# A change to a kernel

A Trainium2 kernel in raw Bass. Each change is traced through the code before it is run; then its result is given, and at the end why.

## The inputs

From the reference program:

~~~python
kernel_name = 'mk_xattn_ffn_d1_seqx_r4_9c85bd'
~~~

The reference program's inputs, by name, type and shape:

~~~text
x: float32 [8, 512, 256]
ctx_1024: float32 [8, 512, 256]
L0_xattn_Wq: float32 [256, 256]
L0_xattn_Wkv: float32 [256, 512]
L0_xattn_Wo: float32 [256, 256]
L0_xattn_rel_bias: float32 [32, 16]
L0_ffn_gate_weight: float32 [32, 256]
L0_ffn_e_score_correction_bias: float32 [32]
L0_ffn_experts_gate_up: float32 [32, 256, 256]
L0_ffn_experts_down: float32 [32, 256, 128]
L0_ffn_shared_gate_w: float32 [256, 256]
L0_ffn_shared_up_w: float32 [256, 256]
L0_ffn_shared_down_w: float32 [256, 256]
~~~

## The kernel

This version passes the check below. Parts that the changes do not touch are left out, as marked.

~~~python
import numpy as np
import concourse.bass as bass
import concourse.mybir as mybir
from contextlib import ExitStack
F32 = mybir.dt.float32
BF16 = mybir.dt.bfloat16
I32 = mybir.dt.int32
U32 = mybir.dt.uint32
ALU = mybir.AluOpType
ACT = mybir.ActivationFunctionType
X = mybir.AxisListType.X
P = 128
B, S, E = 8, 512, 256
H, D = 16, 16
TB = S // P
# ... lines 16 to 25 left out
KQ = len(TERMS) * D
# ... lines 27 to 29 left out
VW = 32
CH = 2 * TB * 4
NS = H * TB
NE, TOPK, NG, TOPG, SCALE = 32, 6, 8, 4, 2.5
GS = NE // NG
FI, SI = 128, 256
REG = B * S + P
# ... lines 37 to 39 left out
NY = TOPK * B * S
SENT = -1e30
class Count:
    def __init__(self, sem, per=1, ahead=2):
        self.sem, self.per, self.ahead = sem, per, ahead
    def value(self, n, part=None):
        return (n + self.ahead) * self.per + (self.per if part is None else part)
def stand_alone(eng, passed):
    eng.sem_inc(passed, 1)
def build(nc, a, out):
    ctx = ExitStack()
    counts = []
    def sem(name):
        return ctx.enter_context(nc.semaphore(name))
    def count(name, per=1, ahead=2):
        c = Count(sem(name), per, ahead)
        counts.append(c)
        return c
    def dram(name, shape, dt):
        return nc.dram_tensor(name, shape, dt, kind="Internal").ap()
# ... lines 60 to 66 stand in the diff
            negmax=dram("negmax", [B, 3, NS, P], BF16),
            x1=dram("x1", [B, P, TB, E], F32),
            base=dram("base", [B, P, TB, E], F32),
            slots=dram("slots", [PADS + P, ROWW], F32),
            tiletab=dram("tiletab", [2, P, 2], I32),
            y=dram("y", [NY, E], F32),
        )
        passed = sem("passed")
        c1, c2 = project_counts(count, sem), attend_counts(count, sem)
        c3, c4, c5 = route_counts(count, sem), expert_counts(count, sem), combine_counts(count, sem)
        with ExitStack() as held:
            ident = held.enter_context(nc.sbuf_tensor("ident", [P, P], F32))
            identb = held.enter_context(nc.sbuf_tensor("identb", [P, P], BF16))
            with (
                nc.sbuf_tensor("near", [P, H, NEAR_W], F32) as near,
                nc.sbuf_tensor("qs", [P, 2, H, S], BF16) as qs,
                nc.sbuf_tensor("ks", [P, 2, H, S], BF16) as ks,
            ):
                tables_out, tables_in = sem("tables_out"), sem("tables_in")
                with (
                    nc.sbuf_tensor("ediag", [H, DIAG], F32) as ediag,
                    nc.sbuf_tensor("krows16", [KS - ROW_MAX, S], BF16) as krows16,
                    nc.sbuf_tensor("fparts", [H, 3, TB * S], BF16) as fparts,
                ):
                    prepare(nc, a, sc, counts, sem, ident, identb, ediag, krows16, fparts, tables_out)
                    project(nc, a, sc, c1, passed, ident, near, tables_out, tables_in, qs, ks, c2)
                attend(nc, a, sc, c2, passed, ident, identb, near, qs, ks)
            with nc.sbuf_tensor("tiles", [1, 2, 2 * P], I32) as tiles:
                with nc.sbuf_tensor("weights", [P, NE * WE], F32) as weights:
                    route(nc, a, sc, c3, passed, ident, tiles, weights, c4["weights"])
                    experts(nc, a, sc, c4, passed, ident, tiles, weights)
            combine(nc, a, sc, c5, out)
def prepare(nc, a, sc, counts, sem, ident, identb, ediag, krows16, fparts, tables_out):
    loaded, dve, pe, act = (sem("prep_" + n) for n in ("loaded", "dve", "pe", "act"))
    with (
        nc.sbuf_tensor("rel", [H, BUCKETS], F32) as rel,
        nc.sbuf_tensor("relmax", [H, 1], F32) as relmax,
        nc.sbuf_tensor("relT", [BUCKETS, H], F32) as relT,
        nc.sbuf_tensor("oh_diag", [BUCKETS, DIAG], F32) as oh_diag,
        nc.sbuf_tensor("oh_far", [BUCKETS, TB * S], F32) as oh_far,
        nc.sbuf_tensor("krows32", [KS - ROW_MAX, S], F32) as krows32,
        nc.sbuf_tensor("frest", [H, 2, TB * S], F32) as frest,
        nc.psum_tensor("pt", [BUCKETS, H], F32) as pt,
        nc.psum_tensor("pd", [H, 512], F32) as pd,
        nc.psum_tensor("pf", [H, TB * S], F32) as pf,
        nc.Block() as block,
    ):
        @block.sync
        def _(sp):
# ... lines 116 to 124 left out
            skewed = bass.AP(tensor=sc["diag"].tensor, offset=0, ap=[[P * (DIAG + P), H], [DIAG + P + 1, P], [1, DIAG]])
            sp.dma_start(skewed, ediag[:, :].rearrange("h (o i) -> h o i", o=1).to_broadcast([H, P, DIAG])).then_inc(tables_out, 16)
# ... lines 127 to 150 left out
            v.tensor_copy(krows16[:, :], krows32[:, :]).then_inc(dve, 1)
        @block.scalar
        def _(s):
            s.wait_ge(pe, 2)
            s.activation(ediag[:, :], pd[:, 0:DIAG], ACT.Exp).then_inc(act, 1)
        @block.tensor
        def _(t):
            t.wait_ge(dve, 3)
            t.transpose(pt[:, :], frest[:, 0, 0:BUCKETS], ident[0:H, 0:H]).then_inc(pe, 1)
            t.wait_ge(dve, 4)
            t.matmul(pd[:, 0:DIAG], relT[:, :], oh_diag[:, :], start=True, stop=True)
            for k in range(TB):
                last = t.matmul(pf[:, k * S:(k + 1) * S], relT[:, :], oh_far[:, k * S:(k + 1) * S], start=True, stop=True)
# ... lines 164 to 170 stand in the diff
        tp=count("pr_tp", 2), xnT=count("pr_xnT", 2), mm=count("pr_mm", 4), part1=count("pr_part1", 4),
        rest=count("pr_rest", 4), part2=count("pr_part2", 4), part3=count("pr_part3", 4),
        vmm=count("pr_vmm", 2), v=count("pr_v", 2),
    )
def project(nc, a, sc, c, passed, ident, near, tables_out, tables_in, qs, ks, c2):
    def pair(name, shape, dt=F32):
        return [es.enter_context(nc.sbuf_tensor(f"pr_{name}{u}", shape, dt)) for u in range(2)]
    with ExitStack() as es:
        wq = es.enter_context(nc.sbuf_tensor("wq", [P, EC, E], F32))
        wkv = es.enter_context(nc.sbuf_tensor("wkv", [P, EC, 2 * E], F32))
# ... lines 181 to 187 stand in the diff
        block = es.enter_context(nc.Block())
        x_rows = a["x"].rearrange("(b t p) e -> b p t e", b=B, t=TB)
        cT_cols = a["ctxT"].rearrange("(c p) (b s) -> b p c s", p=P, b=B)
        parts_d = sc["parts"].rearrange("b k (m p) t s -> b p (k m) (t s)", p=P)
        @block.sync
        def _(sp):
            def load_x(n, u):
                sp.dma_start(x[u][:, :, :], x_rows[bass.ds(n, 1)].rearrange("o p t e -> (o p) t e")).then_inc(c["x_in"][u].sem, 16)
            def load_c(n, u):
                sp.dma_start(cT[u][:, :, :], cT_cols[bass.ds(n, 1)].rearrange("o p c s -> (o p) c s")).then_inc(c["c_in"][u].sem, 16)
            def step(n, u, last):
                if not last:
                    sp.wait_ge(c["xn"].sem, c["xn"].value(n))
                    load_x(n + 2, u)
                sp.wait_ge(c["part3"].sem, c["part3"].value(n))
# ... lines 203 to 210 stand in the diff
            sp.dma_start(wq[:, :, :], a["wq"].rearrange("(c p) e -> p c e", p=P)).then_inc(c["weights"], 16)
            sp.dma_start(wkv[:, :, :], a["wkv"].rearrange("(c p) e -> p c e", p=P)).then_inc(c["weights"], 16)
            load_c(0, 0)
            load_x(1, 1)
            load_c(1, 1)
            sp.wait_ge(tables_out, 80)
            sp.dma_start(near[:, :, :], sc["diag"][:, :, P - 1:P - 1 + NEAR_W].rearrange("h k j -> k h j")).then_inc(tables_in, 16)
            with sp.Fori(0, B // 2 - 1) as it:
                for u in range(2):
# ... lines 220 to 227 stand in the diff
                sp.dma_start(qs[ROW_FAR:KS, u, :, :], sc["far"].rearrange("p k h s -> (p k) h s")).then_inc(c2["rows"], 16)
            sp.wait_ge(tables_in, 16)
            for u in range(2):
                sp.wait_ge(c["parts_out"][u].sem, c["parts_out"][u].value(B // 2 - 1))
# ... lines 232 to 243 stand in the diff
                g.tensor_scalar(var[u][:, :], mv[u][:, :, 1], EPS, None, ALU.add).then_inc(c["rstd"].sem, 1)
                g.wait_ge(c["rstd"].sem, c["rstd"].value(n, 1))
                g.tensor_tensor(rstd[u][:, :], var[u][:, :], half[:, :], ALU.pow).then_inc(c["rstd"].sem, 1)
            with g.Fori(0, B // 2) as it:
                for u in range(2):
                    body(it * 2 + u, u)
        @block.vector
        def _(v):
            def stats(n, u, it):
                v.wait_ge(c["x_in"][u].sem, c["x_in"][u].value(it))
                v.wait_ge(c["rstd"].sem, c["rstd"].value(n - 2))
                v.wait_ge(c["xn"].sem, c["xn"].value(n - 2))
                for t in range(TB):
                    v.bn_stats(st[u][:, t, :], x[u][:, t, :]).then_inc(c["stats"].sem, 1)
                v.wait_ge(c["stats"].sem, c["stats"].value(n, TB))
                stand_alone(v, passed)
                for t in range(TB):
                    v.bn_aggr(mv[u][:, t, :], st[u][:, t, :]).then_inc(c["stats"].sem, 1)
            def normalise(n, u):
                v.wait_ge(c["rstd"].sem, c["rstd"].value(n))
                v.wait_ge(c["tp"].sem, c["tp"].value(n - 2))
                for t in range(TB):
                    v.tensor_scalar(xn[u][:, t, :], x[u][:, t, :], mv[u][:, t, 0:1], rstd[u][:, t:t + 1],
                                    ALU.subtract, ALU.mult).then_inc(c["xn"].sem, 1)
            def split(n, u, it, last):
                v.wait_ge(c["parts_out"][u].sem, c["parts_out"][u].value(it - 1))
                for w in range(4 + 1):
                    if w < 4:
                        v.wait_ge(c["part1"].sem, c["part1"].value(n, w + 1))
                        v.wait_ge(c["part3"].sem, c["part3"].value(n, w - 1))
                        v.tensor_sub(rest[w % 2][:, :], qk[w][:, :], parts[u][:, w, 0, :]).then_inc(c["rest"].sem, 1)
                    if w >= 1:
                        v.wait_ge(c["part2"].sem, c["part2"].value(n, w))
# ... lines 277 to 283 stand in the diff
                if not last:
                    stats(n + 1, 1 - u, it + u)
                split(n, u, it, last)
            with v.Fori(0, B // 2 - 1) as it:
                for u in range(2):
                    body(it * 2 + u, u, it, False)
            body(B - 2, 0, B // 2 - 1, False)
            body(B - 1, 1, B // 2 - 1, True)
        @block.scalar
        def _(s):
            def xnT_out(n, u):
                for i in range(EC):
                    s.wait_ge(c["tp"].sem, c["tp"].value(n, i + 1))
                    s.wait_ge(c["mm"].sem, c["mm"].value(n - 2, 2))
                    s.copy(xnT[u][:, i, :], tp[i][:, :]).then_inc(c["xnT"].sem, 1)
            def body(n, u, it, last):
                s.wait_ge(c["parts_out"][u].sem, c["parts_out"][u].value(it - 1))
                for w in range(4 + 1):
                    if w < 4:
                        s.wait_ge(c["mm"].sem, c["mm"].value(n, w + 1))
                        s.copy(parts[u][:, w, 0, :], qk[w][:, :]).then_inc(c["part1"].sem, 1)
                    if w >= 1:
                        s.wait_ge(c["rest"].sem, c["rest"].value(n, w))
                        s.copy(parts[u][:, w - 1, 1, :], rest[(w - 1) % 2][:, :]).then_inc(c["part2"].sem, 1)
# ... lines 308 to 318 stand in the diff
                    body(it * 2 + u, u, it, False)
            body(B - 2, 0, B // 2 - 1, False)
            body(B - 1, 1, B // 2 - 1, True)
        @block.tensor
        def _(t_):
            def transposes(n, u):
                for i in range(EC):
                    t_.wait_ge(c["xn"].sem, c["xn"].value(n))
                    t_.wait_ge(c["xnT"].sem, c["xnT"].value(n - 1, i + 1))
                    for t in range(TB):
                        last = t_.transpose(tp[i][:, t * P:(t + 1) * P], xn[u][:, t, i * P:(i + 1) * P], ident[:, :])
                    last.then_inc(c["tp"].sem, 1)
            def body(n, u, it, last):
                for w in range(4):
# ... lines 333 to 337 left out
                    t_.wait_ge(c["rest"].sem, c["rest"].value(n - 1, w + 1))
# ... lines 339 to 343 left out
                for k2 in range(2):
                    t_.wait_ge(c["v"].sem, c["v"].value(n - 1, k2 + 1))
                    for k in range(2):
                        kb = 2 * k2 + k
                        for i in range(EC):
                            mm = t_.matmul(vp[k2][:, k, :], cT[u][:, i, kb * P:(kb + 1) * P], wkv[:, i, E:2 * E],
                                           start=(i == 0), stop=(i == EC - 1))
                    mm.then_inc(c["vmm"].sem, 1)
                if not last:
                    transposes(n + 1, 1 - u)
            t_.wait_ge(c["weights"], 32)
            transposes(0, 0)
            with t_.Fori(0, B // 2 - 1) as it:
                for u in range(2):
                    body(it * 2 + u, u, it, False)
            body(B - 2, 0, B // 2 - 1, False)
            body(B - 1, 1, B // 2 - 1, True)
def attend_counts(count, sem):
    return dict(
# ... lines 363 to 369 stand in the diff
        onp=count("at_onp", EC), onT=count("at_onT", EC), wo=count("at_wo", 2), x1=count("at_x1", 2),
    )
NH2 = NS // 2
def score_tiles(k, first):
    if not first:
        return [(1, 2 * k), (1, 2 * k + 1)]
    if k < CH // 4:
        return [(0, NH2 + 4 * k + i) for i in range(4)]
    if k < CH // 2:
        return [(1, 4 * (k - CH // 4) + i) for i in range(4)]
    return [(1, 2 * k), (1, 2 * k + 1)]
AT_MAX, AT_MAX_BACK = CH // 2 - 1, CH // 2 + 1
def second_half_at(first):
    return (CH // 4, CH // 4 + 1, CH // 4 + 2) if first else (0, 2, 3)
AT_O_LAST, AT_ON0, AT_ON1, AT_WO0, AT_WO1 = 4, 6, 8, 10, 11
AT_O = [12, 20, 28]
def load_stacks(sp, sc, qs, ks, loaded, n, odd, half):
    heads = slice(H // 2 * half, H // 2 * (half + 1))
    for i, (qi, ki) in enumerate(TERMS):
        for k, dst, part in ((0, qs, qi), (1, ks, ki)):
            src = sc["parts"][bass.ds(n, 1), k, heads.start * D:heads.stop * D, part, :].rearrange("o (h d) s -> (o d) h s", d=D)
            sp.dma_start(dst[i * D:(i + 1) * D, odd, heads, :], src).then_inc(loaded[half].sem, 16)
def near_range(kb):
    lo, hi = kb * P + NEAR_LO, kb * P + NEAR_LO + NEAR_W
    return max(lo, 0), min(hi, S), max(lo, 0) - lo
def attend(nc, a, sc, c, passed, ident, identb, near, qs, ks):
    with ExitStack() as es:
        def sb(name, shape, dt=F32):
            return es.enter_context(nc.sbuf_tensor("at_" + name, shape, dt))
# ... lines 399 to 405 stand in the diff
        on = sb("on", [P, TB, E])
        onT = sb("onT", [P, EC, S])
        res, x1 = sb("res", [P, TB, E]), sb("x1", [P, TB, E])
        nm, nmr, nmb, nmT = sb("nm", [P, NS]), sb("nmr", [P, 2, NS]), sb("nmb", [P, 3, NS], BF16), sb("nmT", [NH2, 2, 3, P], BF16)
        sp_ = [ps(f"s{i}", [P, S]) for i in range(3)]
        st_ = [ps(f"st{i}", [P, S]) for i in range(3)]
        op = ps("o", [P, S])
        mp = ps("m", [P, TB, P])
        mpb = mp[:, :, :].rearrange("p a b -> p (a b)").bitcast(BF16)
        block = es.enter_context(nc.Block())
        x_rows = a["x"].rearrange("(b t p) e -> b p t e", b=B, t=TB)
        @block.sync
        def _(sp):
            def stacks(n, odd, half):
                load_stacks(sp, sc, qs, ks, c["stack"], n, odd, half)
            def maxima(n, odd, i):
                sp.wait_ge(c["nmT"].sem, c["nmT"].value(n, i + 1))
                sp.dma_start(sc["negmax"][bass.ds(n, 1), :, NH2 * i:NH2 * (i + 1)].rearrange("o t c q -> (o c) t q"),
                             nmT[:, i, :, :]).then_inc(c["nm_out"][i].sem, 16)
# ... lines 425 to 433 stand in the diff
            def residual(n):
                sp.wait_ge(c["x1"].sem, c["x1"].value(n - 1))
                sp.dma_start(res[:, :, :], x_rows[bass.ds(n, 1)].rearrange("o p t e -> (o p) t e")).then_inc(c["res"].sem, 16)
            def batch(n, odd, first, last, before_last=False):
                maxima(n, odd, 1)
                if not last:
                    sp.wait_ge(c["st"].sem, c["st"].value(n - 1))
                    stacks(n + 1, 1 - odd, 1)
                if not first:
# ... lines 443 to 459 stand in the diff
            with sp.Fori(0, B // 2 - 2) as it:
                for u in range(2):
                    batch(it * 2 + (1 + u), 1 - u, False, False)
            batch(B - 3, 1, False, False)
            batch(B - 2, 0, False, False, True)
            batch(B - 1, 1, False, True)
            store(B - 1)
            sp.wait_ge(c["x1_out"].sem, c["x1_out"].value(B - 1))
        @block.vector
        def _(v):
            def row_max(n, j):
                v.wait_ge(c["s"].sem, c["s"].value(n, j + 1))
                if j == 0:
# ... lines 473 to 487 left out
            def normalise(n, g):
                v.wait_ge(c["op"].sem, c["op"].value(n, g + 1))
                heads = mp[:, :, :].rearrange("p t (h w) -> p t h w", w=VW)
                v.wait_ge(c["on"].sem, c["on"].value(n, g))
                v.reciprocal(rc[:, :, :], heads[:, :, :, D]).then_inc(c["rc"].sem, 1)
                v.wait_ge(c["rc"].sem, c["rc"].value(n, g + 1))
                v.wait_ge(c["onp"].sem, c["onp"].value(n - 1))
                v.tensor_tensor(on[:, :, 4 * g * D:4 * (g + 1) * D].rearrange("p t (h d) -> p t h d", d=D), heads[:, :, :, 0:D],
                                rc[:, :, :].rearrange("p t (h o) -> p t h o", o=1).to_broadcast([P, TB, 4, D]), ALU.mult).then_inc(c["on"].sem, 1)
# ... lines 497 to 503 left out
            def batch(n, first, last):
                for k in range(CH):
# ... lines 506 to 514 left out
                    if not first and k in (AT_WO0, AT_WO1):
                        add_residual(n - 1, (AT_WO0, AT_WO1).index(k))
                    if k - 1 in AT_O:
                        normalise(n, AT_O.index(k - 1))
# ... lines 519 to 524 left out
            batch(B - 1, False, True)
            normalise(B - 1, 3)
            for i in range(2):
                add_residual(B - 1, i)
        @block.scalar
        def _(s):
            def exp(n, k):
                s.wait_ge(c["pv"].sem, c["pv"].value(n, (k - 4) // 2 + 1))
                for j in range(2):
                    m = 2 * k + j
                    s.wait_ge(c["st"].sem, c["st"].value(n, m + 1))
                    s.activation(pr[k % 4][:, j, :], st_[m % 3][:, :], ACT.Exp).then_inc(c["ex"].sem, 1)
            def o_out(n, g):
# ... lines 538 to 543 stand in the diff
                s.copy(onT[:, i, :], mp[:, :, :].rearrange("p a b -> p (a b)")).then_inc(c["onT"].sem, 1)
            def nmT_out(n, i):
                s.wait_ge(c["nmp"].sem, c["nmp"].value(n, i + 1))
                s.wait_ge(c["nm_out"][i].sem, c["nm_out"][i].value(n - 1))
                s.copy(nmT[:, i, :, :].rearrange("c t q -> c (t q)"), mpb[0:NH2, 0:3 * P]).then_inc(c["nmT"].sem, 1)
            def batch(n, first, last):
# ... lines 550 to 564 stand in the diff
                batch(n, False, False)
            batch(B - 1, False, True)
            o_out(B - 1, 3)
            for i in range(EC):
                onT_out(B - 1, i)
        @block.gpsimd
        def _(g_):
            def batch(n):
                for k in range(CH):
                    g, kb, two = k // 8, k // 2 % TB, k % 2
                    lo, hi, at = near_range(kb)
                    h = 4 * g + 2 * two
# ... lines 577 to 582 stand in the diff
        def _(t):
            def scores(n, odd, j):
                h, qb = j // TB, j % TB
                if j == 0 or j >= 3:
                    t.wait_ge(c["mx"].sem, c["mx"].value(n, max(j - 2, 0)))
                if j in (0, NH2):
                    stack = c["stack"][j // NH2]
                    t.wait_ge(stack.sem, stack.value(n))
                t.matmul(sp_[j % 3][:, :], qs[0:KQ, odd, h, qb * P:(qb + 1) * P], ks[0:KQ, odd, h, :], start=True, stop=True).then_inc(c["s"].sem, 1)
            def chunk(n, odd, k, between):
                g, kb, two = k // 8, k // 2 % TB, k % 2
                if k in (0, CH // 2):
                    nm_in = c["nm_in"][k // (CH // 2)]
                    t.wait_ge(nm_in.sem, nm_in.value(n))
                for j in range(2):
                    h = 4 * g + 2 * two + j
                    if j:
                        between()
                    m = 2 * k + j
                    if m == 0 or m >= 3:
                        t.wait_ge(c["ex"].sem, c["ex"].value(n, max(m - 2, 0)))
                    t.matmul(st_[m % 3][:, :], ks[0:KS, odd, h, kb * P:(kb + 1) * P], qs[0:KS, odd, h, :],
                             start=True, stop=True).then_inc(c["st"].sem, 1)
            def values(n, i):
# ... lines 607 to 613 stand in the diff
                    last = t.matmul(op[32 * hh:32 * hh + VW, :], vt[:, kb, 4 * g + hh, :], pr[k % 4][:, hh % 2, :],
                                    start=(kb == 0), stop=(kb == TB - 1))
                last.then_inc(c["pv"].sem, 1)
            def o_back(n, g, misc_free):
                t.wait_ge(c["o"].sem, c["o"].value(n, g + 1))
                misc_free()
                for q in range(TB):
                    last = t.transpose(mp[:, q, :], o_sb[g % 2][:, q * P:(q + 1) * P], ident[:, :])
                last.then_inc(c["op"].sem, 1)
            def on_back(n, i):
                if i == 0:
                    t.wait_ge(c["on"].sem, c["on"].value(n))
                else:
# ... lines 627 to 648 left out
            def batch(n, odd, first, last):
                for k in range(CH):
                    todo = [] if last else score_tiles(k, first)
                    def one():
                        if todo:
                            ahead, j = todo.pop(0)
                            scores(n + ahead, (odd + ahead) % 2, j)
                    chunk(n, odd, k, one)
                    one()
                    if k == 1 and not first:
                        values(n - 1, CH // 2 - 1)
# ... lines 660 to 666 left out
                    if not first:
# ... lines 668 to 670 left out
                        if k in (AT_ON0, AT_ON1):
                            on_back(n - 1, (AT_ON0, AT_ON1).index(k))
                        if k in (AT_WO0, AT_WO1):
                            project_out(n - 1, (AT_WO0, AT_WO1).index(k))
                    if k == AT_MAX_BACK and not last:
                        maxima_back(n + 1, 0, lambda: t.wait_ge(c["on"].sem, c["on"].value(n, 1)))
                    if k in AT_O:
                        g = AT_O.index(k)
# ... lines 679 to 698 left out
            values(B - 1, CH // 2 - 1)
# ... lines 700 to 704 left out
def route_counts(count, sem):
    return dict(
        once=sem("rt_once"), init=sem("rt_init"), end=sem("rt_end"), pads=sem("rt_pads"), padrow=sem("rt_padrow"),
        tab=sem("rt_tab"), tiles=sem("rt_tiles"), dummy=sem("rt_dummy"),
        x_in=[count(f"rt_x_in{u}", 16) for u in range(2)], base_in=[count(f"rt_base_in{u}", 16) for u in range(2)], base_out=[count(f"rt_base_out{u}", 16) for u in range(2)],
        scat=[count(f"rt_scat{u}", 16 * TB * TOPK, 0) for u in range(2)],
        stats=count("rt_stats", 8), rstd=count("rt_rstd", 2), xn=count("rt_xn", TB), tp=count("rt_tp", 2),
        xT=count("rt_xT", 2), lg=count("rt_lg"), ex=count("rt_ex"), r=count("rt_r", R_STEPS),
        cnt=count("rt_cnt"), up=count("rt_up", TB), silu=count("rt_silu", TB), h=count("rt_h", TB),
        ht=count("rt_ht", TB), hT=count("rt_hT", TB), dn=count("rt_dn", TB), base=count("rt_base", TB), rows=count("rt_rows", TB),
    )
R_STEPS = 46
def route(nc, a, sc, c, passed, ident, tiles, weights, weights_in):
    with ExitStack() as es:
        def sb(name, shape, dt=F32):
            return es.enter_context(nc.sbuf_tensor("rt_" + name, shape, dt))
        def pair(name, shape, dt=F32):
            return [sb(f"{name}{u}", shape, dt) for u in range(2)]
        def ps(name, shape, dt=F32):
            return es.enter_context(nc.psum_tensor("rt_" + name, shape, dt))
        gate, wsh, wsd = sb("gate", [P, EC, NE]), sb("wsh", [P, EC, 2 * SI]), sb("wsd", [P, SI // P, E])
        ebias, earlier, regions = sb("ebias", [P, NE]), sb("earlier", [P, NG, NG]), sb("regions", [P, NE])
        before, ones = sb("before", [P, P], BF16), sb("ones", [P, P], BF16)
        before32, half = sb("before32", [P, P]), sb("half", [P, TB])
        x, xn, rows, xT = pair("x", [P, TB, E]), pair("xn", [P, TB, E]), pair("rows", [P, TB, TOPK, ROWW]), pair("xT", [P, EC, S])
        st, mv, var, rstd = pair("st", [P, TB, 6]), pair("mv", [P, TB, 2]), pair("var", [P, TB]), pair("rstd", [P, TB])
        base = pair("base", [P, TB, E])
        slots = pair("slots", [P, TB, TOPK], U32)
        ex, sig, sfc = sb("ex", [P, TB, NE]), sb("sig", [P, TB, NE]), sb("sfc", [P, TB, NE])
        gmax, gcmp, geq, rank = sb("gmax", [P, TB, NG]), sb("gcmp", [P, TB, NG, NG]), sb("geq", [P, TB, NG, NG]), sb("rank", [P, TB, NG])
        cand, left, top = sb("cand", [P, TB, NE + 8]), sb("left", [P, TB, NE + 8]), sb("top", [P, TB, 8])
        sel, selb, wgt = sb("sel", [P, TB, NE]), sb("selb", [P, TB, NE], BF16), sb("wgt", [P, TB, NE])
        wsum, winv = sb("wsum", [P, TB]), sb("winv", [P, TB])
        cnt, key, ktop = sb("cnt", [P, TB + 1, NE]), sb("key", [P, TB, NE]), sb("ktop", [P, TB, 8])
        hit, dst = sb("hit", [P, TB, TOPK, NE]), sb("dst", [P, TB, TOPK], I32)
        sg, h, hT = pair("sg", [P, SI]), pair("h", [P, SI]), pair("hT", [P, SI // P, P])
        padrow, padidx = sb("padrow", [P, ROWW]), sb("padidx", [P, NE], I32)
        ends, starts, ntile = sb("ends", [P, NE]), sb("starts", [P, NE]), sb("ntile", [P, NE])
        nti, zero = sb("nti", [P, NE], I32), sb("zero", [P, NE])
        index, ind, ind2 = sb("index", [P, 2]), sb("ind", [P, 2, NE]), sb("ind2", [P, 2, NE])
        num, start, tab_i = sb("num", [P, 2]), sb("start", [P, 2]), sb("tab_i", [P, 2, 2], I32)
        tp = [ps(f"tp{i}", [P, S]) for i in range(EC)]
# ... lines 747 to 759 left out
        def pad(eng, experts):
            with eng.Fori(experts.start // 4, experts.stop // 4) as e4:
                for e in range(4):
                    at = eng.value_load(padidx[0:1, bass.ds(e4 * 4 + e, 1)], min_val=0, max_val=PADS - P)
                    eng.dma_start(sc["slots"][bass.ds(at, P), :], padrow[:, :]).then_inc(c["pads"], 16)
        @block.sync
        def _(sp):
            def load(n, u):
                sp.dma_start(x[u][:, :, :], sc["x1"][bass.ds(n, 1)].rearrange("o p t e -> (o p) t e")).then_inc(c["x_in"][u].sem, 16)
# ... lines 769 to 773 left out
            def load_base(n, u):
                sp.dma_start(base[u][:, :, :], sc["x1"][bass.ds(n, 1)].rearrange("o p t e -> (o p) t e")).then_inc(c["base_in"][u].sem, 16)
            def store_base(n, u, it):
                sp.wait_ge(c["base"].sem, c["base"].value(n))
                sp.dma_start(sc["base"][bass.ds(n, 1)].rearrange("o p t e -> (o p) t e"), base[u][:, :, :]).then_inc(c["base_out"][u].sem, 16)
            def body(n, u, it, first, last):
# ... lines 780 to 787 left out
                part = bass.ds(n * (NE // B * WE), NE // B * WE)
                sp.dma_start(weights[:, part], a["experts"][:, part]).then_inc(weights_in, 16)
# ... lines 790 to 807 left out
        def _(g):
            init = c["init"]
            g.memset(half[:, :], -0.5).then_inc(init, 1)
            g.memset(ones[:, :], 1.0).then_inc(init, 1)
# ... lines 812 to 818 left out
            g.iota(index[:, :], [[1, 2]], base=0, channel_multiplier=2, allow_small_or_imprecise_dtypes=True).then_inc(init, 1)
            g.wait_ge(init, 10)
            g.memset(padrow[:, E + 1:E + 2].bitcast(I32), 1 << 20).then_inc(c["padrow"], 1)
            def norm(n, u):
# ... lines 823 to 826 left out
                g.tensor_tensor(rstd[u][:, :], var[u][:, :], half[:, :], ALU.pow).then_inc(c["rstd"].sem, 1)
            def body(n, u, it, first, last):
# ... lines 829 to 831 left out
                for t in range(TB):
                    for j in range(TOPK):
                        g.indirect_dma_start(sc["slots"], bass.IndirectOffsetOnAxis(ap=slots[u][:, t, j:j + 1], axis=0),
# ... lines 835 to 843 left out
        def _(v):
# ... lines 845 to 847 left out
            def stats(n, u, it):
                v.wait_ge(c["x_in"][u].sem, c["x_in"][u].value(it))
                v.wait_ge(c["xn"].sem, c["xn"].value(n - 2))
                for t in range(TB):
                    v.bn_stats(st[u][:, t, :], x[u][:, t, :]).then_inc(c["stats"].sem, 1)
                v.wait_ge(c["stats"].sem, c["stats"].value(n, TB))
                stand_alone(v, passed)
                for t in range(TB):
                    v.bn_aggr(mv[u][:, t, :], st[u][:, t, :]).then_inc(c["stats"].sem, 1)
# ... lines 857 to 872 left out
            def choose(n, u, it, between):
# ... lines 874 to 931 left out
                step(lambda: v.tensor_tensor(hit[:, :, :, :], hit[:, :, :, :],
                                             wgt[:, :, :].rearrange("p t (o e) -> p t o e", o=1).to_broadcast([P, TB, TOPK, NE]), ALU.mult),
                     lambda: v.tensor_scalar(dst[:, :, :], dst[:, :, :], float(S * TOPK), None, ALU.add))
# ... lines 935 to 962 left out
            v.tensor_scalar(num[:, :], index[:, :], 0.5, None, ALU.mult).then_inc(c["init"], 1)
# ... lines 964 to 971 left out
            step(lambda: v.tensor_tensor(ind[:, :, :], i3(index[:, :]), e3(ends[:, :]), ALU.is_ge))
# ... lines 973 to 976 left out
            step(lambda: v.tensor_sub(start[:, :], index[:, :], start[:, :]))
# ... lines 978 to 987 left out
        def _(s):
            def xT_out(n, u):
                for i in range(EC):
                    s.wait_ge(c["tp"].sem, c["tp"].value(n, i + 1))
                    s.wait_ge(c["up"].sem, c["up"].value(n - 2))
                    s.copy(xT[u][:, i, :], tp[i][:, :]).then_inc(c["xT"].sem, 1)
            def copy_rows(n, u, it, t):
# ... lines 995 to 998 left out
                s.copy(rows[u][:, t, :, 0:E], xn[u][:, t:t + 1, :].to_broadcast([P, TOPK, E])).then_inc(c["rows"].sem, 1)
            def shared(n, t):
# ... lines 1001 to 1004 left out
                if t:
                    s.wait_ge(c["ht"].sem, c["ht"].value(n, t))
                    s.wait_ge(c["dn"].sem, c["dn"].value(n, t - 2))
                    s.copy(hT[(t - 1) % 2][:, :, :], hp[:, 0:SI // P, :]).then_inc(c["hT"].sem, 1)
# ... lines 1009 to 1026 left out
        def _(t_):
# ... lines 1028 to 1059 left out
            def counts(n):
# ... lines 1061 to 1063 left out
                t_.matmul(lp[:, 2, :, :].rearrange("p t e -> p (t e)"), ones[:, :], flat, start=True, stop=True).then_inc(c["cnt"].sem, 1)
# ... lines 1065 to 1095 left out
XR = 16
YR = 8
WE = (EC * 2 * FI) + E
def expert_counts(count, sem):
    def each(name, per=1, ahead=2, ring=2):
        return [count(f"ex_{name}{u}", per, ahead) for u in range(ring)]
    return dict(
        weights=sem("ex_weights"), x_in=each("x_in", 16, ring=XR), y_out=each("y_out", 16, 0, YR),
# ... lines 1104 to 1106 left out
def experts(nc, a, sc, c, passed, ident, tiles, weights):
    with ExitStack() as es:
# ... lines 1109 to 1137 left out
        def entry(eng, which, n, top):
            return eng.value_load(tiles[0:1, which, bass.ds(n, 1)], min_val=0, max_val=top)
        @block.sync
        def _(sp):
            def load(n, u):
                sp.dma_start(x[u][:, :], sc["slots"][bass.ds(entry(sp, 0, n, PADS), P), :]).then_inc(c["x_in"][u].sem, 16)
# ... lines 1144 to 1151 left out
        def _(g):
            def body(u, it, at, first, last):
                g.wait_ge(step("y", u).sem, at("y", u))
                stand_alone(g, passed)
                g.indirect_dma_start(sc["y"], bass.IndirectOffsetOnAxis(ap=x[u][:, E + 1:E + 2].bitcast(U32), axis=0),
# ... lines 1157 to 1161 left out
        def _(s):
            def hT_out(v, at, first):
# ... lines 1164 to 1166 left out
                s.copy(hT[v % 2][:, :], hp[v % 2][:, 0:P]).then_inc(step("hT", v).sem, 1)
            def xT_out(v, at):
                s.wait_ge(step("tp", v).sem, at("tp", v))
                s.copy(xT[v % 2][:, :, :], tp_[v % 2]).then_inc(step("xT", v).sem, 1)
# ... lines 1171 to 1198 left out
        def _(t):
# ... lines 1200 to 1206 left out
            def down(v, at, w, first):
# ... lines 1208 to 1210 left out
                t.matmul(dp[v % 2][:, 0:E], hT[v % 2][:, :], weights[:, bass.ds(w + EC * 2 * FI, E)],
# ... lines 1212 to 1216 left out
            def body(u, it, at, first, last):
                held[u] = weights_of(it * U + u)
                t.wait_ge(step("xT", u).sem, at("xT", u))
                for i in range(EC):
                    mm = t.matmul(up[u % 2][:, 0:2 * FI], xT[u % 2][:, i, :],
                                  weights[:, bass.ds(held[u] + i * 2 * FI, 2 * FI)], start=(i == 0), stop=(i == EC - 1))
# ... lines 1223 to 1233 left out
            t.wait_ge(c["weights"], 16 * B)
# ... lines 1235 to 1241 left out
def combine_counts(count, sem):
    def each(name):
        return [count(f"co_{name}{u}", 16) for u in range(CR)]
    return dict(base_in=each("base_in"), y_in=each("y_in"), yp_in=each("yp_in"), out=each("out"),
                add=count("co_add", TOPK), addp=count("co_addp", TOPK))
def combine(nc, a, sc, c, out):
    U = CR
    with ExitStack() as es:
# ... lines 1250 to 1255 left out
        def _(sp):
            def load(it, u):
                n = it * U + u
                for k, tiles in ((c["y_in"], slice(0, CV)), (c["yp_in"], slice(CV, TB))):
                    sp.dma_start(y[u][:, tiles, :, :].rearrange("p t j e -> p t (j e)"),
                                 y_rows[bass.ds(n, 1), :, tiles].rearrange("o p t e -> (o p) t e")).then_inc(k[u].sem, 16)
            def load_base(it, u):
                sp.dma_start(acc[u][:, :, :], sc["base"][bass.ds(it * U + u, 1)].rearrange("o p t e -> (o p) t e")).then_inc(c["base_in"][u].sem, 16)
# ... lines 1264 to 1272 left out
        def _(s):
            with s.Fori(0, B // U) as it:
                for u in range(U):
                    for k in (c["add"], c["addp"]):
                        s.wait_ge(k.sem, k.value(it * U + u))
                    s.dma_start(out_rows[bass.ds(it * U + u, 1)].rearrange("o p t e -> (o p) t e"), acc[u][:, :, :]).then_inc(c["out"][u].sem, 16)
# ... lines 1279 to 1296 left out
def shape_constants():
    bucket = np.searchsorted(BUCKET_STARTS, np.arange(S), side="right") - 1
# ... lines 1299 to 1301 left out
    u = np.arange(S)[None, :] - P * np.arange(TB)[:, None]
    far = np.where(u < NEAR_LO, BUCKETS - 1, np.where(u >= NEAR_LO + NEAR_W, BUCKETS // 2 - 1, -1)).reshape(-1)
    onehot_far = (far[None, :] == np.arange(BUCKETS)[:, None]).astype(np.float32)
    blocks = (np.arange(S)[None, :] // P == np.arange(TB)[:, None]).astype(np.float32)
    krows = np.concatenate([np.ones((3, S), np.float32), blocks, blocks, blocks])
    g = np.arange(NG)
    return dict(
        eye=np.eye(P, dtype=np.float32), onehot_diag=onehot_diag, onehot_far=onehot_far, krows=krows,
        before=np.triu(np.ones((P, P), np.float32), 1),
        earlier=np.broadcast_to((g[None, :] < g[:, None]).astype(np.float32).reshape(1, -1), (P, NG * NG)).copy(),
        regions=np.broadcast_to(np.arange(NE, dtype=np.float32)[None, :] * REG, (P, NE)).copy(),
    )
def arrays_of(i):
# ... lines 1315 to 1318 left out
    return dict(
        x=t(n("x").reshape(B * S, E)), ctxT=t(n("ctx_1024").reshape(B * S, E).T),
# ... lines 1321 to 1329 left out
def kernel(**inputs):
# ... lines 1331 to 1335 left out
    out = nc.dram_tensor("out", (B * S, E), F32, kind="ExternalOutput").ap()
    build(nc, a, out)
    r = run_bass_kernel_spmd(nc, [{"in_" + k: v for k, v in arrays.items()}], core_ids=[0])
    return r.results[0]["out"].reshape(B, S, E)
~~~

## The check

Each version is built for the chip and then run in the instruction-level simulator with its race detector on. The run must end, and the outputs must be finite and agree with the reference within bounds. A version can fail by a data race, a semaphore race, a deadlock, NaN or inf, wrong values, a read of memory that it has not written, or a refusal by the build. The simulator fills memory that was never written with NaN and refuses most reads of bytes that still belong to an earlier tile.

## Change 1, to the kernel above

~~~diff
--- before.py
+++ after.py
@@ -60,7 +60,7 @@
     with ctx:
         sc = dict(
             parts=dram("parts", [B, 2, E, 3, S], BF16),
-            v=dram("v", [B, P, TB, H, VW], F32),
+            v=dram("v", [B, P, H // 4, TB, 4 * D], F32),
             diag=dram("diag", [H, P, DIAG + P], F32),
             krows=dram("krows", [KS - ROW_MAX, S], BF16),
             far=dram("far", [3, TB, H, S], BF16),
@@ -164,7 +164,7 @@
             last.then_inc(pe, 1)
 def project_counts(count, sem):
     return dict(
-        weights=sem("pr_weights"), ones=sem("pr_ones"),
+        weights=sem("pr_weights"), half=sem("pr_half"),
         x_in=[count(f"pr_x_in{u}", 16) for u in range(2)], c_in=[count(f"pr_c_in{u}", 16) for u in range(2)],
         parts_out=[count(f"pr_parts_out{u}", 16) for u in range(2)], v_out=[count(f"pr_v_out{u}", 16) for u in range(2)],
         stats=count("pr_stats", 8), rstd=count("pr_rstd", 2), xn=count("pr_xn", TB),
@@ -181,7 +181,7 @@
         half = es.enter_context(nc.sbuf_tensor("half", [P, TB], F32))
         x, xn, xnT, cT = pair("x", [P, TB, E]), pair("xn", [P, TB, E]), pair("xnT", [P, EC, S]), pair("cT", [P, EC, S])
         st, mv, var, rstd = pair("st", [P, TB, 6]), pair("mv", [P, TB, 2]), pair("var", [P, TB]), pair("rstd", [P, TB])
-        parts, vt, rest = pair("parts", [P, 4, 3, S], BF16), pair("vt", [P, TB, H, VW]), pair("rest", [P, S])
+        parts, vt, rest = pair("parts", [P, 4, 3, S], BF16), pair("vt", [P, H // 4, TB, 4 * D]), pair("rest", [P, S])
         tp = [es.enter_context(nc.psum_tensor(f"pr_tp{i}", [P, S], F32)) for i in range(EC)]
         qk = [es.enter_context(nc.psum_tensor(f"pr_qk{i}", [P, S], F32)) for i in range(4)]
         vp = [es.enter_context(nc.psum_tensor(f"pr_vp{i}", [P, 2, E], F32)) for i in range(2)]
@@ -203,8 +203,7 @@
                 sp.dma_start(parts_d[bass.ds(n, 1)].rearrange("o p w s -> (o p) w s"),
                              parts[u][:, :, :, :].rearrange("p w t s -> p w (t s)")).then_inc(c["parts_out"][u].sem, 16)
                 sp.wait_ge(c["v"].sem, c["v"].value(n))
-                sp.dma_start(sc["v"][bass.ds(n, 1)].rearrange("o p k h w -> (o p) (k h w)"),
-                             vt[u][:, :, :, :].rearrange("p k h w -> p (k h w)")).then_inc(c["v_out"][u].sem, 16)
+                sp.dma_start(sc["v"][bass.ds(n, 1)].rearrange("o p g k w -> (o p) g k w"), vt[u][:, :, :, :]).then_inc(c["v_out"][u].sem, 16)
                 if not last:
                     load_c(n + 2, u)
             load_x(0, 0)
@@ -220,8 +219,7 @@
                     step(it * 2 + u, u, False)
             step(B - 2, 0, True)
             sp.wait_ge(c["parts_out"][0].sem, c["parts_out"][0].value(0))
-            for half in range(2):
-                load_stacks(sp, sc, qs, ks, c2["stack"], 0, 0, half)
+            load_stacks(sp, sc, qs, ks, c2["stack"], 0, 0, 0)
             step(B - 1, 1, True)
             for u in range(2):
                 sp.dma_start(ks[ROW_MAX:KS, u, :, :], sc["krows"].rearrange("r (o s) -> r o s", o=1).to_broadcast([KS - ROW_MAX, H, S])).then_inc(c2["rows"], 16)
@@ -232,12 +230,8 @@
                 sp.wait_ge(c["v_out"][u].sem, c["v_out"][u].value(B // 2 - 1))
         @block.gpsimd
         def _(g):
-            for u in range(2):
-                g.memset(vt[u][:, :, :, :], 0.0).then_inc(c["ones"], 1)
-            g.memset(half[:, :], -0.5).then_inc(c["ones"], 1)
-            g.wait_ge(c["ones"], 3)
-            for u in range(2):
-                g.memset(vt[u][:, :, :, D:D + 1], 1.0).then_inc(c["ones"], 1)
+            g.memset(half[:, :], -0.5).then_inc(c["half"], 1)
+            g.wait_ge(c["half"], 1)
             def body(n, u):
                 g.wait_ge(c["stats"].sem, c["stats"].value(n))
                 stand_alone(g, passed)
@@ -277,7 +271,6 @@
                         v.tensor_sub(parts[u][:, w - 1, 2, :], rest[(w - 1) % 2][:, :], parts[u][:, w - 1, 1, :]).then_inc(c["part3"].sem, 1)
                     if w == 2 and not last:
                         normalise(n + 1, 1 - u)
-            v.wait_ge(c["ones"], 5)
             stats(0, 0, 0)
             normalise(0, 0)
             def body(n, u, it, last):
@@ -308,11 +301,10 @@
                 s.wait_ge(c["v_out"][u].sem, c["v_out"][u].value(it - 1))
                 for i in range(2):
                     s.wait_ge(c["vmm"].sem, c["vmm"].value(n, i + 1))
-                    s.copy(vt[u][:, 2 * i:2 * i + 2, :, 0:D],
-                           vp[i][:, :, :].rearrange("p k (h d) -> p k h d", h=H)).then_inc(c["v"].sem, 1)
+                    s.copy(vt[u][:, :, 2 * i:2 * i + 2, :],
+                           vp[i][:, :, :].rearrange("p k (g w) -> p g k w", w=4 * D)).then_inc(c["v"].sem, 1)
                 if not last:
                     xnT_out(n + 1, 1 - u)
-            s.wait_ge(c["ones"], 5)
             xnT_out(0, 0)
             with s.Fori(0, B // 2 - 1) as it:
                 for u in range(2):
@@ -363,7 +355,7 @@
         once=sem("at_once"), rows=sem("at_rows"),
         stack=[count(f"at_stack{i}", 16 * 2 * len(TERMS)) for i in range(2)], res=count("at_res", 16),
         nm_out=[count(f"at_nm_out{i}", 16) for i in range(2)], nm_in=[count(f"at_nm_in{i}", 16) for i in range(2)], x1_out=count("at_x1_out", 16),
-        v_in=[count(f"at_v_in{g}", 16) for g in range(4)],
+        v_in=count("at_v_in", 16), v=count("at_v", H // 4), v_ones=sem("at_v_ones"),
         s=count("at_s", NS), mx=count("at_mx", NS, 3), nm=count("at_nm", 10), nmp=count("at_nmp", 2), nmT=count("at_nmT", 2),
         st=count("at_st", 2 * CH), ex=count("at_ex", 2 * CH), mul=count("at_mul", CH), pv=count("at_pv", CH // 2),
         o=count("at_o", 4), op=count("at_op", 4), rc=count("at_rc", 4), on=count("at_on", 4),
@@ -399,7 +391,7 @@
         def ps(name, shape, dt=F32):
             return es.enter_context(nc.psum_tensor("at_" + name, shape, dt))
         wo = sb("wo", [P, EC, E])
-        vt = sb("vt", [P, TB, H, VW])
+        vc, vt = sb("vc", [P, H // 4, TB, 4 * D]), sb("vt", [P, TB, H, VW])
         pr = [sb(f"pr{i}", [P, 2, S]) for i in range(4)]
         o_sb = [sb(f"o{i}", [P, S]) for i in range(2)]
         rc = sb("rc", [P, TB, 4])
@@ -425,9 +417,8 @@
                 sp.wait_ge(c["nm_out"][i].sem, c["nm_out"][i].value(n))
                 sp.dma_start(qs[ROW_MAX:ROW_FAR, odd, H // 2 * i:H // 2 * (i + 1), :].rearrange("t h s -> t (h s)"),
                              sc["negmax"][bass.ds(n, 1), :, NH2 * i:NH2 * (i + 1)].rearrange("o t c q -> (o t) (c q)")).then_inc(c["nm_in"][i].sem, 16)
-            def v_group(n, g):
-                sp.dma_start(vt[:, :, 4 * g:4 * g + 4, :].rearrange("p k h w -> p k (h w)"),
-                             sc["v"][bass.ds(n, 1), :, :, 4 * g:4 * g + 4, :].rearrange("o p k h w -> (o p) k (h w)")).then_inc(c["v_in"][g].sem, 16)
+            def values_in(n):
+                sp.dma_start(vc[:, :, :, :], sc["v"][bass.ds(n, 1)].rearrange("o p g k w -> (o p) g k w")).then_inc(c["v_in"].sem, 16)
             def store(n):
                 sp.wait_ge(c["x1"].sem, c["x1"].value(n))
                 sp.dma_start(sc["x1"][bass.ds(n, 1)].rearrange("o p t e -> (o p) t e"), x1[:, :, :]).then_inc(c["x1_out"].sem, 16)
@@ -443,17 +434,15 @@
                     store(n - 1)
                 residual(n)
                 if not last:
-                    for g in range(4):
-                        sp.wait_ge(c["pv"].sem, c["pv"].value(n, 4 * g + 4))
-                        v_group(n + 1, g)
-                        if g == 2:
-                            maxima(n + 1, 1 - odd, 0)
-                        if g == 1 and not before_last:
-                            sp.wait_ge(c["st"].sem, c["st"].value(n, CH))
-                            stacks(n + 2, odd, 0)
+                    sp.wait_ge(c["v"].sem, c["v"].value(n))
+                    values_in(n + 1)
+                    if not before_last:
+                        sp.wait_ge(c["st"].sem, c["st"].value(n, CH))
+                        stacks(n + 2, odd, 0)
+                    maxima(n + 1, 1 - odd, 0)
             sp.dma_start(wo[:, :, :], a["wo"].rearrange("(c p) e -> p c e", p=P)).then_inc(c["once"], 16)
-            for g in range(4):
-                v_group(0, g)
+            values_in(0)
+            stacks(0, 0, 1)
             maxima(0, 0, 0)
             stacks(1, 1, 0)
             batch(0, 0, True, False)
@@ -538,6 +527,10 @@
                 s.wait_ge(c["pv"].sem, c["pv"].value(n, 4 * g + 4))
                 s.wait_ge(c["op"].sem, c["op"].value(n, g - 1))
                 s.copy(o_sb[g % 2][:, :], op[:, :]).then_inc(c["o"].sem, 1)
+            def v_out(n, g):
+                if g == 0:
+                    s.wait_ge(c["v_in"].sem, c["v_in"].value(n))
+                s.copy(vt[:, :, 4 * g:4 * g + 4, 0:D], vc[:, g, :, :].rearrange("p k (h d) -> p k h d", d=D)).then_inc(c["v"].sem, 1)
             def onT_out(n, i):
                 s.wait_ge(c["onp"].sem, c["onp"].value(n, i + 1))
                 s.wait_ge(c["wo"].sem, c["wo"].value(n - 1))
@@ -550,15 +543,21 @@
                 for k in range(CH):
                     if not first and k == 2:
                         o_out(n - 1, 3)
+                        v_out(n, 3)
                     if not first and k in (AT_ON0 + 1, AT_ON1 + 1):
                         onT_out(n - 1, (AT_ON0 + 1, AT_ON1 + 1).index(k))
                     if k in (10, 18, 26):
                         o_out(n, (10, 18, 26).index(k))
+                        if not last:
+                            v_out(n + 1, (10, 18, 26).index(k))
                     if k == second_half_at(first)[2]:
                         nmT_out(n, 1)
                     if not last and k == AT_MAX_BACK + 1:
                         nmT_out(n + 1, 0)
                     exp(n, k)
+            s.wait_ge(c["v_ones"], 2)
+            for g in range(4):
+                v_out(0, g)
             nmT_out(0, 0)
             batch(0, True, False)
             with s.Fori(1, B - 1) as n:
@@ -577,6 +576,9 @@
                     g_.wait_ge(c["ex"].sem, c["ex"].value(n, 2 * k + 2))
                     g_.tensor_tensor(pr[k % 4][:, :, lo:hi], pr[k % 4][:, :, lo:hi], near[:, h:h + 2, at:at + hi - lo],
                                      ALU.mult).then_inc(c["mul"].sem, 1)
+            g_.memset(vt[:, :, :, D:VW], 0.0).then_inc(c["v_ones"], 1)
+            g_.wait_ge(c["v_ones"], 1)
+            g_.memset(vt[:, :, :, D:D + 1], 1.0).then_inc(c["v_ones"], 1)
             with g_.Fori(0, B) as n:
                 batch(n)
         @block.tensor
@@ -607,7 +609,7 @@
                 g, kb = i // TB, i % TB
                 t.wait_ge(c["mul"].sem, c["mul"].value(n, 2 * i + 2))
                 if kb == 0:
-                    t.wait_ge(c["v_in"][g].sem, c["v_in"][g].value(n))
+                    t.wait_ge(c["v"].sem, c["v"].value(n, g + 1))
                     t.wait_ge(c["o"].sem, c["o"].value(n, g))
                 for hh in range(4):
                     k = 2 * i + hh // 2
~~~

### Trace

1. Hunks in order.
- `sc["v"]` becomes `[B, P, H // 4, TB, 4 * D]`, without the padding columns.
- Semaphore `pr_ones` is replaced by `pr_half`.
- Project's `vt` pair becomes `[P, 4, 4, 64]`.
- The project store of `vt` becomes one DMA in `g k w` order.
- `load_stacks` for batch 0 keeps only half 0; half 1 moves to attend.
- Project GpSimd loses the `vt` memsets and waits `half` >= 1. VectorE and ScalarE lose `wait_ge(c["ones"], 5)`.
- The ScalarE copy from `vp` is reshaped.
- Attend counts: four `v_in` become one; `v` (4 per batch) and `v_ones` are new.
- New SBUF buffer `vc`, 4096 bytes per partition.
- Sync: `v_group` becomes `values_in`. The batch tail waits `v`, loads `vc`, then does stacks half 0 and maxima half 0.
- ScalarE: new `v_out` before the loop, at k == 2, and at k in (10, 18, 26).
- GpSimd: two memsets of `vt` padding columns.
- TensorE `values`: waits `v` instead of `v_in[g]`.

2. Project, shapes. For i = 0 the destination `vt[u][:, :, 0:2, :]` is [128, 4, 2, 64]. The source `vp[0]` is [128, 2, 256], rearranged with w = 64 to p, g = 4, k = 2, w = 64. The shapes match, and head 4g + h lands in group g at columns 16h to 16h + 15. ScalarE reading PSUM and writing fp32 SBUF is legal. The two copies cover k 0..1 and 2..3, so all 1024 elements are written before `sp.wait_ge(c["v"].sem, c["v"].value(n))`. The DRAM layout agrees.

3. Project, removed waits. Did `ones` >= 5 protect anything besides `vt`? It ordered the GpSimd memsets of `vt` before ScalarE's copies, and those memsets are gone. `half` is used only by GpSimd's `pow`, behind `g.wait_ge(c["half"], 1)`. One increment, one wait: it holds.

4. The padding of attend's `vt`. The first memset covers columns 16..31, `wait_ge(v_ones, 1)` follows, then column 16 gets 1.0. ScalarE waits `v_ones` >= 2, then writes columns 0..15. TensorE reads all 32 columns after `c["v"].value(n, g + 1)`, and that count comes from ScalarE, which waited for both memsets. The bytes are written and ordered before the first matmul.

5. Reuse of `vt` and `vc`. Could `v_out(n + 1, 0)` overwrite values still in use by batch n? It follows `o_out(n, 0)`, which waits `pv.value(n, 4)`: the four `values` steps of group 0. Group 3 follows `o_out(n - 1, 3)`, which waits pv 16. For `vc`, sync waits `v.value(n)`, all four copies of batch n, before `values_in(n + 1)`. No overwrite race appears.

6. Moved stacks. `stacks(0, 0, 1)` in attend fills `stack[1]` for batch 0, and `scores` at j == 32 waits `stack[1].value(0)`. Batch 0's parts were stored, and `parts_out` was awaited, in project. That move is complete on the printed lines.

7. Now the order of sync against ScalarE, batch 0. Constants: CH = 2*4*4 = 32, NS = 64, NH2 = 32. Sync before the batch: `wo`, `values_in(0)`, `stacks(0, 0, 1)`, `maxima(0, 0, 0)`, `stacks(1, 1, 0)`. Then `batch(0, 0, True, False)` starts with `maxima(n, odd, 1)`, whose first line is `sp.wait_ge(c["nmT"].sem, c["nmT"].value(n, i + 1))`, here `nmT.value(0, 2)` = 2*2 + 2 = 6. Only further down come `sp.wait_ge(c["v"].sem, c["v"].value(n))` and `values_in(1)`.

8. ScalarE, batch 0. Before the loop it does `v_out(0, 0..3)` (`v_in.value(0)` = 2*16 + 16 = 48, met by `values_in(0)`) and `nmT_out(0, 0)`, which brings nmT to 5 from the start value of 4 that `value` implies. The sixth increment is `nmT_out(0, 1)`, at `k == second_half_at(first)[2]`. With first true the tuple is (CH // 4, CH // 4 + 1, CH // 4 + 2) = (8, 9, 10), so it falls at k == 10.

9. What stands before it at k == 10? The loop body tests `if k in (10, 18, 26)` first: `o_out(0, 0)`, then, since `last` is False, `v_out(1, 0)`. With g == 0 that executes `s.wait_ge(c["v_in"].sem, c["v_in"].value(1))`, that is 3*16 + 16 = 64. Only `values_in(0)` has been issued, so the semaphore stands at 48. `nmT_out(0, 1)` is printed after this branch, in the same ScalarE stream.

10. Can another path release it? `v_in` is incremented only by `values_in`, called by sync for batch 0 and then inside `batch(n)` with n + 1. `values_in(1)` lies behind `maxima(0, 0, 1)` in sync's stream, and that waits for nmT 6. nmT is incremented only in `nmT_out`, on ScalarE, behind `v_out(1, 0)`. The cycle is closed: sync waits on ScalarE's `nmT_out(0, 1)`, and ScalarE waits on sync's `values_in(1)`. The Trainium skill's overview states that each engine has its own instruction stream and that engines meet only through semaphores, so no timing loosens it.

11. Is k == 10 reached? `o_out(0, 0)` needs pv 4, made from the first eight chunks, whose maxima half 0 loads before the batch. The bodies that schedule `values` on TensorE are partly left out. If they did not allow it, progress would stop earlier, which is also a hang.

12. Steady batches, briefly. At n = 1, `second_half_at(False)[2]` = 3, so nmT comes before k == 10. Sync, however, runs `store(0)` and `residual(1)` before `values_in(2)`, and both wait x1 of batch 0. x1 takes two increments, and its second `project_out` is issued on TensorE at k == 11, after `chunk(11)`. Its second matmul, m = 23, waits `ex.value(1, 21)`, which needs the first exp of chunk 10, printed after `v_out(2, 0)`. This is a second cycle, resting on the left-out bodies of `project_out` and `add_residual`, and it lies behind the first.

13. Space: `vc` adds 4 KiB in attend. The total cannot be formed because NEAR_W is left out, and the project buffers shrink. Operand forms of the new DMAs and copies stay within 3 free dimensions.

14. Weighing. The data orderings of `vt`, `vc`, the padding and the moved stacks close. The wait placement does not: in batch 0 ScalarE waits at k == 10 for a load that sync issues only after ScalarE's later step of the same k. It is met on every schedule, before any output is stored. A deadlock is the forecast.

Verdict before the run: it deadlocks (chance of passing: 3 in 100).

### Result

The version deadlocked.

~~~text
DeadlockException: Deadlock detected!
simulate(): machine quiescent with 22 timeline(s) still parked — deadlock:
  core 0 I-1090: parked on SemWait { wait: SyncWait { sync_type: semaphore, id: 140, ant_name: Some("at_nmT"), wait_mode: sem_ge_imm, wait_value: Some(6), wait_reg: None }, receive_overhead_ns: 0 }
  core 0 I-1669: parked on SemWait { wait: SyncWait { sync_type: semaphore, id: 136, ant_name: Some("at_s"), wait_mode: sem_ge_imm, wait_value: Some(206), wait_reg: None }, receive_overhead_ns: 7 }
  core 0 I-2305: parked on SemWait { wait: SyncWait { sync_type: semaphore, id: 133, ant_name: Some("at_v_in"), wait_mode: sem_ge_imm, wait_value: Some(64), wait_reg: None }, receive_overhead_ns: 8 }
[cut]
~~~

## Trying a fix

Steps 7 to 10 found it: I-1090's wait for `at_nmT` 6 is `maxima(0, 0, 1)`, and I-2305's for `at_v_in` 64 is `v_out(1, 0)`. `values_in(n + 1)` must precede `maxima(n, odd, 1)`, `store` and `residual`, which also ends step 12's cycle.

~~~diff
--- before.py
+++ after.py
@@ -427,4 +427,7 @@
                 sp.dma_start(res[:, :, :], x_rows[bass.ds(n, 1)].rearrange("o p t e -> (o p) t e")).then_inc(c["res"].sem, 16)
             def batch(n, odd, first, last, before_last=False):
+                if not last:
+                    sp.wait_ge(c["v"].sem, c["v"].value(n))
+                    values_in(n + 1)
                 maxima(n, odd, 1)
                 if not last:
@@ -435,6 +438,4 @@
                 residual(n)
                 if not last:
-                    sp.wait_ge(c["v"].sem, c["v"].value(n))
-                    values_in(n + 1)
                     if not before_last:
                         sp.wait_ge(c["st"].sem, c["st"].value(n, CH))
~~~

At the head, the wait for `v.value(n)` is met before the loop for batch 0 and by `v_out(n, 3)` at k == 2 afterwards, before `nmT_out(n, 1)` at k == 3. The load of `vc` thus comes before k == 10 needs it, and after all four copies. No count or space changes. The risk is a left-out TensorE wait before `values(n - 1, 15)`, or a race hidden so far; both look unlikely. Chance of passing: 88 in 100.

The patched version passed the check.

The pass confirms that loading before `maxima(n, odd, 1)`, `store` and `residual` removes the deadlock and that no race was hidden behind it; the patched version was not run on a chip. It cures the fault and keeps `vc` with its single load. The cause's "must precede" is too strong: `v_out(n + 1, 0)` could likely stand at a later k instead, which rests on left-out lines. The moved wait for `v.value(n)` holds back nothing that `maxima(n, odd, 1)` does not, since `v_out(n, 3)` already precedes `nmT_out(n, 1)`.

## Why change 1 failed

The rule: a load that an engine awaits must not be queued behind a wait that needs, directly or through other engines, an increment which that engine makes only after its wait for the load. It comes from the code's waits, with the statement of the Trainium skill's overview that engines run their own streams and meet only through semaphores. A chip would hang too (not run).

In the kernel before the change, TensorE alone waited on `v_in`, for batch n in `values(n, i)`, so no step of ScalarE's batch n waited for the load of batch n + 1.

The trace in hindsight. The forecast was right, and steps 7 to 10 decided it. Step 8's words "the sixth increment" are loose: from the start value of 4 it is the second increment, the one that brings the count to 6.

Step 11 rested on left-out TensorE lines. The wait at 64 settles it, because ScalarE reaches it only after `o_out(0, 0)`.

Step 12's second cycle, resting on the left-out `project_out` and `add_residual`, was not run, since batch 0 stops first. The patched version does not have it: `values_in(2)` then precedes `store(0)` and `residual(1)`. The space total in step 13 could not be formed; the build produced a program that ran, which settles it.

To carry over. When a change gives an in-order engine a new wait on a load, list what the issuing queue must pass before that load, and check that none of it needs an increment the waiting engine makes only after the new wait, starting with the first batch, whose indices differ.
